# A change to a kernel

A Trainium2 kernel in raw Bass. Each change is traced through the code before it is run; then its result is given, and at the end why.

## The reference

~~~python
import numpy as np
import jax
import jax.numpy as jnp
def _softmax(x, axis=-1):
    return jax.nn.softmax(x, axis=axis)
def _gelu(x):
    return jax.nn.gelu(x, approximate=True)
def _silu(x):
    return jax.nn.silu(x)
def _sigmoid(x):
    return jax.nn.sigmoid(x)
def _layernorm(x, axis=-1, eps=1e-05):
    m = jnp.mean(x, axis=axis, keepdims=True)
    v = jnp.var(x, axis=axis, keepdims=True)
    return (x - m) / jnp.sqrt(v + eps)
def _scatter_add(tgt, idx, src, axis=0):
    return tgt.at[idx].add(src)
def _segment_sum(src, seg, n):
    return jax.ops.segment_sum(src, seg, n)
kernel_name = 'mk_cond_resid_d1_seqx_r8_a8d91d'
def setup_inputs(seed: int=0):
    np.random.seed(seed)
    _w = jnp.asarray
    def _rec_inputs():
        import jax
        import jax.numpy as jnp
        _rk = jax.random.key(seed)
        x = -0.000125 + 0.9999 * jax.random.normal(jax.random.fold_in(_rk, 1), (128, 32, 512), jnp.float32)
        _lenS = 32 - jax.random.randint(jax.random.fold_in(_rk, 7), (128,), 0, max(1, 32 // 4) + 1, jnp.int32)
        _lenS2 = 32 - jax.random.randint(jax.random.fold_in(_rk, 8), (128,), 0, max(1, 32 // 4) + 1, jnp.int32)
        itok_B_3_7 = jax.random.randint(jax.random.fold_in(_rk, 11), (128,), 3, 8, jnp.int32)
        return (x, itok_B_3_7)
    x, itok_B_3_7 = _rec_inputs()
    def _L0_cond_setup():
        import jax, jax.numpy as jnp
        import numpy as np
        MAX_LORAS, OUT, IN = (8, 512, 512)
        B, S = (4, 256)
        key = jax.random.key(seed)
        k1, k2, k3 = jax.random.split(key, 3)
        x = jax.random.normal(k1, (B, S, IN), dtype=jnp.float32)
        weight = jax.random.normal(k2, (MAX_LORAS, OUT, IN), dtype=jnp.float32) * 0.02
        adapter_ids = jax.random.randint(k3, (B,), 0, MAX_LORAS, dtype=jnp.int32)
        return {'x': x, 'weight': weight, 'adapter_ids': adapter_ids}
    _L0_cond_all = _L0_cond_setup()
    _L0_cond_in = {k: v for k, v in _L0_cond_all.items() if k in ('weight',)}
    del _L0_cond_all
    return {'x': x, 'itok_B_3_7': itok_B_3_7, 'L0_cond_weight': _L0_cond_in['weight']}
def reference(x, itok_B_3_7, L0_cond_weight):
    import jax
    import jax.numpy as jnp
    def _L0_cond_ref(x, weight, adapter_ids):
        import jax, jax.numpy as jnp
        import numpy as np
        MAX_LORAS, OUT, IN = (8, 512, 512)
        B, S = (4, 256)
        w = weight[adapter_ids]
        return jnp.einsum('bsi,boi->bso', x, w)
    x = x + _L0_cond_ref(x, L0_cond_weight, itok_B_3_7)
    return x
_drawn_inputs = setup_inputs
def setup_inputs(seed=0):
    import zlib
    import numpy as np
    out = dict(_drawn_inputs(seed))
    spreads = {}
    factors = {}
    for name, (base, spread) in spreads.items():
        noise = np.random.default_rng([zlib.crc32(name.encode()), seed]).standard_normal(out[name].shape)
        drawn = base * np.exp(spread * noise) if base else spread * noise
        out[name] = jnp.asarray(drawn.astype(out[name].dtype))
    for name, factor in factors.items():
        out[name] = (out[name] * factor).astype(out[name].dtype)
    return out
~~~

## The kernel

This version passes the check below. Lines that stand in the diff are not repeated here, as marked.

~~~python
from contextlib import ExitStack
import numpy as np
import concourse.bass as bass
from concourse import mybir
from concourse.alu_op_type import AluOpType as ALU
B, S, D, ADAPTERS = 128, 32, 512, 8
P = 128
SEQS = P // S
MIN_TILES = B // SEQS
MAX_TILES = (B + ADAPTERS * (SEQS - 1)) // SEQS
# ... lines 11 to 32 stand in the diff
        def sb(name, shape, dt):
            return ctx.enter_context(nc.sbuf_tensor(name, shape, dt))
        def ps(name, shape, dt):
            return ctx.enter_context(nc.psum_tensor(name, shape, dt))
        def sem(name):
            return ctx.enter_context(nc.semaphore(name))
        w_hi = sb("w_hi", [P, ADAPTERS, CHUNKS, D], f32r)
        w_lo = sb("w_lo", [P, ADAPTERS, CHUNKS, D], f32r)
        w_raw = [sb(f"w_raw{n}", [P, CHUNKS, D], f32) for n in range(W_BUFS)]
        x_raw = [sb(f"x_raw{n}", [P, SEQS, CHUNKS, S], f32) for n in range(X_BUFS)]
        xt_hi = [sb(f"xt_hi{n}", [P, CHUNKS, SEQS, S], f32r) for n in range(XT_BUFS)]
        xt_lo = [sb(f"xt_lo{n}", [P, CHUNKS, SEQS, S], f32r) for n in range(XT_BUFS)]
        out_tile = [sb(f"out_tile{n}", [P, D], f32) for n in range(OUT_BUFS)]
        row_of = sb("row_of", [P, MAX_TILES], i32)
        seq_of = sb("seq_of", [1, SLOTS], i32)
        spare = sb("spare", [1, TAIL_SLOTS], f32)
# ... lines 49 to 82 stand in the diff
        own_ready = sem("own_ready")
        counts_ready = sem("counts_ready")
        ranks_ready = sem("ranks_ready")
        slots_ready = sem("slots_ready")
        slots_summed = sem("slots_summed")
        seqs_ready = sem("seqs_ready")
        rows_ready = sem("rows_ready")
        tables_ready = sem("tables_ready")
        route_step = sem("route_step")
# ... lines 92 to 97 stand in the diff
        w_hi_ready = sem("w_hi_ready")
        w_lo_ready = sem("w_lo_ready")
# ... lines 100 to 112 stand in the diff
            else:
# ... lines 114 to 180 stand in the diff
            pool.wait_ge(identity_clean, 1)
# ... lines 182 to 188 stand in the diff
                    out=out_rows, out_offset=bass.IndirectOffsetOnAxis(ap=row_of[:, t:t + 1], axis=0),
# ... lines 190 to 202 stand in the diff
                if j >= W_BUFS:
# ... lines 204 to 253 stand in the diff
            def link(ins):
# ... lines 255 to 294 stand in the diff
                for c in range(chunks.start, chunks.stop):
                    wait_w_loaded(dve, j, c)
                nc.vector.tensor_tensor(diagonal, diagonal, identity[:, chunks, :], ALU.add).then_inc(w_plus_one, 1)
            def split_weight(j, c):
                dve.wait_ge(w_hi_ready, j * CHUNKS + c + 1)
                nc.vector.tensor_tensor(w_lo[:, j, c, :], w_raw[j % W_BUFS][:, c, :], w_hi[:, j, c, :].bitcast(f32),
                                        ALU.subtract).then_inc(w_lo_ready, 1)
            def split_x(t):
                dve.wait_ge(x_hi_ready, t + 1)
                nc.vector.tensor_tensor(xt_lo[t % XT_BUFS][:, :, :, :],
# ... lines 305 to 319 stand in the diff
                last = nc.vector.tensor_scalar(row_of[rows, :], by_place[rows, m, :], float(S),
# ... lines 321 to 371 stand in the diff
                    multiply(t, rank_of(t))
def kernel(**inputs):
    import concourse.bacc as bacc
    from concourse.bass_utils import run_bass_kernel_spmd
    x = np.asarray(inputs["x"])
    weight = np.asarray(inputs["L0_cond_weight"])
    x_t = np.zeros((B + 1, P, CHUNKS, S), x.dtype)
    x_t[:B] = x.reshape(B, S, CHUNKS, P).transpose(0, 3, 2, 1)
    w_t = np.ascontiguousarray(weight.reshape(ADAPTERS, D, CHUNKS, P).transpose(0, 3, 2, 1))
    arrays = {"in_x": x_t, "in_ids": np.ascontiguousarray(inputs["itok_B_3_7"]), "in_weight": w_t}
    nc = bacc.Bacc("TRN2", target_bir_lowering=False, num_devices=1)
    args = [nc.dram_tensor(name, a.shape, mybir.dt.from_np(a.dtype), kind="ExternalInput").ap()
            for name, a in arrays.items()]
    out = nc.dram_tensor("out", (B + TAIL_SLOTS, S, D), mybir.dt.float32, kind="ExternalOutput").ap()
    routed_adapter_kernel(nc, *args, out)
    result = run_bass_kernel_spmd(nc, [arrays], core_ids=[0])
    return np.asarray(result.results[0]["out"])[:B]
~~~

## The check

Each version is built for the chip and then run in the instruction-level simulator with its race detector on. The run must end, and the outputs must be finite and agree with the reference within bounds. A version can fail by a data race, a semaphore race, a deadlock, NaN or inf, wrong values, a read of memory that it has not written, or a refusal by the build. The simulator fills memory that was never written with NaN and refuses most reads of bytes that still belong to an earlier tile.

## Change 1, to the kernel above

~~~diff
--- before.py
+++ after.py
@@ -11,22 +11,28 @@
 SLOTS = SEQS * MAX_TILES
 CHUNKS = D // P
 X_BUFS = 6
-XT_BUFS = 3
+XT_BUFS = 4
 W_BUFS = 3
-OUT_BUFS = 4
-ROUND = MIN_TILES // ADAPTERS
-SP_STORES_FROM = MIN_TILES - ROUND
+OUT_BANKS = 4
+OUT_BUFS = 8
+LEAD = XT_BUFS - 1
+TAIL_FROM = 30
+PAIR = 2
 FIRST_SLOTS = 4 * SEQS
-WARM_UP = 30
+FIRST_ADAPTER = ADAPTERS - 1
+FIRST_KEY = 2048
+WARM = 2 * P
+WARM_UPS = (8, 5, 2, 28)
 NO_ROW = B * S
 NO_SEQ = B
-TAIL_SLOTS = SLOTS - SEQS * SP_STORES_FROM
+TAIL_SLOTS = SLOTS - SEQS * TAIL_FROM
 KEY = ADAPTERS
-MAX_KEY = MIN_TILES * KEY + ADAPTERS - 1
+MAX_KEY = B * KEY + ADAPTERS - 1 + FIRST_KEY
+IN_TABLE = "the table is written from slots that the program has counted itself, all below this bound"
 def routed_adapter_kernel(nc, x_t, ids, w_t, out):
     f32, f32r, bf16, i32 = (mybir.dt.float32, mybir.dt.float32r, mybir.dt.bfloat16, mybir.dt.int32)
     COPY = mybir.ActivationFunctionType.Copy
-    SP_ENGINE = mybir.EngineType.SP
+    SP_ENGINE, ACT_ENGINE = mybir.EngineType.SP, mybir.EngineType.Activation
     out_rows = out.rearrange("b s d -> (b s) d")
     ctx = ExitStack()
     with ctx:
@@ -49,34 +55,37 @@
         seq_to = sb("seq_to", [1, TAIL_SLOTS], i32)
         rank_of_tile = sb("rank_of_tile", [1, MAX_TILES], i32)
         tile_count = sb("tile_count", [1, 1], i32)
+        tail_count = sb("tail_count", [1, 1], i32)
         identity = sb("identity", [P, CHUNKS, P], f32)
         earlier = sb("earlier", [P, P], bf16)
-        ones = sb("ones", [P, P], bf16)
+        ones = sb("ones", [P, WARM], bf16)
+        eights = sb("eights", [P, P], bf16)
         adapter_no = sb("adapter_no", [P, ADAPTERS], f32)
-        slot_no = sb("slot_no", [P, SLOTS], f32)
+        key_base = sb("key_base", [1, ADAPTERS], bf16)
+        place_no = sb("place_no", [P, SLOTS], f32)
         seq_off = sb("seq_off", [P, P], bf16)
         row_in_seq = sb("row_in_seq", [P, 1], i32)
         row_base = sb("row_base", [P, 1], f32)
         ids_i = sb("ids_i", [P, 1], i32)
         is_own = sb("is_own", [P, ADAPTERS], bf16)
         tiles_i = sb("tiles_i", [P, ADAPTERS], i32)
-        key = sb("key", [P, ADAPTERS], f32)
         sorted_key = sb("sorted_key", [1, ADAPTERS], i32)
         masked = sb("masked", [P, ADAPTERS], f32)
         own_key = sb("own_key", [P, 1], f32)
         own_rank = sb("own_rank", [P, 1], f32)
         own_rank_b = sb("own_rank_b", [P, 1], bf16)
-        start_slot = sb("start_slot", [P, 1], f32)
-        slot = sb("slot", [P, 1], f32)
+        first_tile = sb("first_tile", [P, 1], f32)
+        place = sb("place", [P, 1], f32)
         in_slot = sb("in_slot", [P, SLOTS], bf16)
         tiles_f = sb("tiles_f", [1, 1], f32)
         warm = sb("warm", [1, 1], f32)
-        out_ps = [ps(f"out_ps{n}", [P, D], f32) for n in range(OUT_BUFS)]
-        count_ps = ps("count_ps", [P, 2, ADAPTERS], f32)
+        out_ps = [ps(f"out_ps{n}", [P, D], f32) for n in range(OUT_BANKS)]
+        count_ps = ps("count_ps", [P, 3, ADAPTERS], f32)
         slot_ps = ps("slot_ps", [P, SLOTS], f32)
-        rank_ps = ps("rank_ps", [1, MAX_TILES], f32)
-        warm_ps = ps("warm_ps", [P, P], f32)
-        counts, earlier_own = count_ps[:, 0, :], count_ps[:, 1, :]
+        table_ps = ps("table_ps", [1, FIRST_SLOTS + MAX_TILES], f32)
+        warm_ps = ps("warm_ps", [P, WARM], f32)
+        first_ps, rank_ps = table_ps[:, 0:FIRST_SLOTS], table_ps[:, FIRST_SLOTS:FIRST_SLOTS + MAX_TILES]
+        keys, counts, earlier_own = count_ps[:, 0, :], count_ps[:, 1, :], count_ps[:, 2, :]
         ids_loaded = sem("ids_loaded")
         constants_ready = sem("constants_ready")
         identity_clean = sem("identity_clean")
@@ -92,6 +101,7 @@
         x_loaded = [sem(f"x_loaded{n}") for n in range(X_BUFS)]
         w0_loaded = [sem(f"w0_loaded{c}") for c in range(CHUNKS)]
         w_loaded = [sem(f"w_loaded{n}") for n in range(W_BUFS)]
+        x0_half_ready = sem("x0_half_ready")
         x_hi_ready = sem("x_hi_ready")
         x_lo_ready = sem("x_lo_ready")
         w_plus_one = sem("w_plus_one")
@@ -100,13 +110,13 @@
         product_ready = sem("product_ready")
         out_copied = sem("out_copied")
         stored = [sem(f"stored{n}") for n in range(OUT_BUFS)]
-        tail_stored = [sem(f"tail_stored{n}") for n in range(OUT_BUFS)]
-        CONSTANTS = {"ones": 1, "adapter_no": 2, "earlier": 3, "slot_no": 4, "seq_off": 5, "row_in_seq": 6, "identity": 7}
+        tail_stored = sem("tail_stored")
+        all_stored = sem("all_stored")
+        CONSTANTS = {"ones": 1, "eights": 2, "adapter_no": 3, "key_base": 5, "earlier": 6, "place_no": 7, "seq_off": 8,
+                     "row_in_seq": 9, "identity": 10}
         def load_rank_0(eng, chunks):
-            a = eng.value_load(sorted_key[0:1, 0:1], min_val=0, max_val=MAX_KEY) & (KEY - 1)
             for c in chunks:
-                eng.dma_start(w_raw[0][:, c, :], w_t[bass.ds(a, 1), :, c, :].rearrange("a p o -> (a p) o")
-                              ).then_inc(w0_loaded[c], 16)
+                eng.dma_start(w_raw[0][:, c, :], w_t[FIRST_ADAPTER, :, c, :]).then_inc(w0_loaded[c], 16)
         def wait_w_loaded(eng, rank, c):
             if rank == 0:
                 eng.wait_ge(w0_loaded[c], 16)
@@ -114,67 +124,79 @@
                 loads_into_buffer = rank // W_BUFS + (rank % W_BUFS != 0)
                 eng.wait_ge(w_loaded[rank % W_BUFS], 16 * loads_into_buffer)
         def weight_steps(t):
-            rank, c = (t - 1) // CHUNKS + 1, (t - 1) % CHUNKS
-            return [(rank, c)] if 1 <= rank < ADAPTERS and t >= 1 else []
+            if t == 0:
+                return [(1, c) for c in range(CHUNKS)]
+            rank, c = (t - 1) // CHUNKS + 2, (t - 1) % CHUNKS
+            return [(rank, c)] if rank < ADAPTERS else []
+        def values_of(engine, table, columns, highest):
+            _, values = nc.values_load_multi_w_load_instructions(
+                table[0:1, columns], engines=[engine], min_val=0, max_val=highest,
+                skip_runtime_bounds_check_because=IN_TABLE)
+            return values
+        def load_x(eng, n, m, b):
+            eng.dma_start(x_raw[n][:, m, :, :], x_t[bass.ds(b, 1), :, :, :].rearrange("b p c r -> (b p) c r")
+                          ).then_inc(x_loaded[n], 16)
+        def store(eng, n, m, b):
+            eng.dma_start(out[bass.ds(b, 1), :, :].rearrange("b s d -> (b s) d"),
+                          out_tile[n][S * m:S * m + S, :]).then_inc(tail_stored, 16)
         def conditional(eng, t, tiles):
             return eng.If(tiles > t)
         block = ctx.enter_context(nc.Block())
         @block.sync
         def _(sp):
             sp.dma_start(ids_i[:, :], ids.rearrange("(b o) -> b o", o=1)).then_inc(ids_loaded, 16)
-            sp.wait_ge(ranks_ready, 1)
             load_rank_0(sp, (0, 1))
-            def seqs(table, t, highest):
-                _, values = nc.values_load_multi_w_load_instructions(
-                    table[0:1, SEQS * t:SEQS * t + SEQS], engines=[SP_ENGINE], min_val=0, max_val=highest)
-                return values
-            def load_x(t):
+            def load_tile(t, values):
                 n = t % X_BUFS
                 if t >= X_BUFS:
                     sp.wait_ge(x_lo_ready, t - X_BUFS + 1)
-                for m, b in enumerate(seqs(seq_of, t, NO_SEQ)):
-                    sp.dma_start(x_raw[n][:, m, :, :], x_t[bass.ds(b, 1), :, :, :].rearrange("b p c r -> (b p) c r")
-                                 ).then_inc(x_loaded[n], 16)
-            def store(t):
-                n = t % OUT_BUFS
-                values = seqs(seq_to, t - SP_STORES_FROM, B + TAIL_SLOTS - 1)
+                for m, b in enumerate(values):
+                    load_x(sp, n, m, b)
+            def load_pair(t):
+                values = values_of(SP_ENGINE, seq_of, slice(SEQS * t, SEQS * (t + PAIR)), NO_SEQ)
+                for i in range(PAIR):
+                    load_tile(t + i, values[SEQS * i:SEQS * i + SEQS])
+            sp.wait_ge(seqs_ready, 1)
+            first = values_of(SP_ENGINE, seq_of, slice(0, 2 * SEQS), NO_SEQ)
+            load_tile(0, first[0:2])
+            load_tile(1, first[SEQS:2 * SEQS])
+            load_pair(2)
+            sp.wait_ge(seqs_ready, 2)
+            for t in range(FIRST_SLOTS // SEQS, MIN_TILES, PAIR):
+                load_pair(t)
+            sp.wait_ge(tables_ready, 2)
+            tiles = sp.value_load(tile_count[0:1, 0:1], min_val=MIN_TILES, max_val=MAX_TILES)
+            for t in range(MIN_TILES, MAX_TILES):
+                with conditional(sp, t, tiles):
+                    load_tile(t, values_of(SP_ENGINE, seq_of, slice(SEQS * t, SEQS * t + SEQS), NO_SEQ))
+            def store_tile(t):
+                at = SEQS * (t - TAIL_FROM)
+                values = values_of(SP_ENGINE, seq_to, slice(at, at + 2), B + TAIL_SLOTS - 1)
                 sp.wait_ge(out_copied, t + 1)
                 for m, b in enumerate(values):
-                    sp.dma_start(out[bass.ds(b, 1), :, :].rearrange("b s d -> (b s) d"),
-                                 out_tile[n][S * m:S * m + S, :]).then_inc(tail_stored[n], 16)
-            sp.wait_ge(seqs_ready, 1)
-            for t in range(FIRST_SLOTS // SEQS):
-                load_x(t)
-            sp.wait_ge(seqs_ready, 2)
-            sp.wait_ge(tables_ready, 1)
-            for t in range(FIRST_SLOTS // SEQS, MIN_TILES):
-                load_x(t)
-            tiles = sp.value_load(tile_count[0:1, 0:1], min_val=MIN_TILES, max_val=MAX_TILES)
-            for t in range(SP_STORES_FROM, MAX_TILES):
-                if t + ROUND < MAX_TILES:
-                    with conditional(sp, t + ROUND, tiles):
-                        load_x(t + ROUND)
-                if t < MIN_TILES:
-                    store(t)
-                else:
-                    with conditional(sp, t, tiles):
-                        store(t)
-            for t in range(MIN_TILES - OUT_BUFS, MIN_TILES):
-                sp.wait_ge(tail_stored[t % OUT_BUFS], 16 * SEQS * ((t - SP_STORES_FROM) // OUT_BUFS + 1))
+                    store(sp, t % OUT_BUFS, m, b)
+            for t in range(TAIL_FROM, MIN_TILES):
+                store_tile(t)
             for t in range(MIN_TILES, MAX_TILES):
                 with conditional(sp, t, tiles):
-                    sp.wait_ge(tail_stored[t % OUT_BUFS], 16 * SEQS * ((t - SP_STORES_FROM) // OUT_BUFS + 1))
+                    store_tile(t)
+            tail_tiles = sp.value_load(tail_count[0:1, 0:1], min_val=MIN_TILES - TAIL_FROM, max_val=MAX_TILES - TAIL_FROM)
+            sp.wait_ge(tail_stored, tail_tiles * (16 * SEQS))
+            sp.sem_inc(all_stored, 1)
         @block.gpsimd
         def _(pool):
             def iota(out_, pattern, base, per_partition):
                 nc.gpsimd.iota(out_, pattern, base=base, channel_multiplier=per_partition,
                                allow_small_or_imprecise_dtypes=True).then_inc(constants_ready, 1)
             nc.gpsimd.memset(ones[:, :], 1.0).then_inc(constants_ready, 1)
+            nc.gpsimd.memset(eights[:, :], float(KEY)).then_inc(constants_ready, 1)
             iota(adapter_no[:, :], [[1, ADAPTERS]], 0, 0)
-            pool.wait_ge(constants_ready, CONSTANTS["ones"])
-            nc.gpsimd.affine_select(out=earlier[:, :], in_=ones[:, :], compare_op=ALU.is_ge, fill=0.0,
+            iota(key_base[:, :], [[1, ADAPTERS]], 0, 0)
+            pool.wait_ge(constants_ready, CONSTANTS["key_base"] - 1)
+            nc.gpsimd.memset(key_base[:, FIRST_ADAPTER:FIRST_ADAPTER + 1], float(FIRST_KEY)).then_inc(constants_ready, 1)
+            nc.gpsimd.affine_select(out=earlier[:, :], in_=ones[:, 0:P], compare_op=ALU.is_ge, fill=0.0,
                                     base=-1, pattern=[[1, P]], channel_multiplier=-1).then_inc(constants_ready, 1)
-            iota(slot_no[:, :], [[1, SLOTS]], 0, 0)
+            iota(place_no[:, :], [[1, SLOTS]], 0, 0)
             iota(seq_off[:, :], [[0, P]], -B, 1)
             nc.gpsimd.iota(row_in_seq[:, :], [[0, 1]], base=0, channel_multiplier=1).then_inc(constants_ready, 1)
             nc.gpsimd.memset(identity[:, :, :], 0.0).then_inc(identity_clean, 1)
@@ -182,7 +204,7 @@
             nc.gpsimd.affine_select(out=identity[:, :, :], in_=identity[:, :, :], compare_op=ALU.not_equal, fill=1.0,
                                     base=0, pattern=[[0, CHUNKS], [-1, P]], channel_multiplier=1).then_inc(constants_ready, 1)
             pool.wait_ge(rows_ready, 1)
-            for t in range(SP_STORES_FROM):
+            for t in range(TAIL_FROM):
                 n = t % OUT_BUFS
                 pool.wait_ge(out_copied, t + 1)
                 nc.gpsimd.indirect_dma_start(
@@ -190,13 +212,15 @@
                     in_=out_tile[n][:, :], in_offset=None,
                     bounds_check=NO_ROW - 1, oob_is_err=False).then_inc(stored[n], 16)
             for n in range(OUT_BUFS):
-                pool.wait_ge(stored[n], 16 * (SP_STORES_FROM // OUT_BUFS))
+                pool.wait_ge(stored[n], 16 * ((TAIL_FROM - 1 - n) // OUT_BUFS + 1))
         @block.scalar
         def _(act):
+            load_rank_0(act, (2, 3))
             act.wait_ge(constants_ready, CONSTANTS["ones"])
             nc.scalar.activation(warm[:, :], ones[0:1, 0:1], COPY)
-            act.wait_ge(ranks_ready, 1)
-            load_rank_0(act, (2, 3))
+            act.wait_ge(seqs_ready, 1)
+            for m, b in enumerate(values_of(ACT_ENGINE, seq_of, slice(2, SEQS), NO_SEQ)):
+                load_x(act, 0, m + 2, b)
             def load_rank(j):
                 n = j % W_BUFS
                 k = act.value_load(sorted_key[0:1, j:j + 1], min_val=0, max_val=MAX_KEY)
@@ -204,50 +228,64 @@
                     act.wait_ge(w_lo_ready, (j - W_BUFS) * CHUNKS + CHUNKS)
                 act.dma_start(w_raw[n][:, :, :], w_t[bass.ds(k & (KEY - 1), 1), :, :, :].rearrange("a p c o -> (a p) c o"),
                               cond=k >= KEY if j >= W_BUFS else None, max_dma_last_dim=4 * D).then_inc(w_loaded[n], 16)
+            def x_hi_part(t, chunks):
+                return nc.scalar.activation(xt_hi[t % XT_BUFS][:, chunks, :, :],
+                                            x_raw[t % X_BUFS][:, :, chunks, :].rearrange("p m c r -> p c m r"), COPY)
             def split_x(t):
                 act.wait_ge(x_loaded[t % X_BUFS], 16 * SEQS * (t // X_BUFS + 1))
                 if t >= XT_BUFS:
                     act.wait_ge(product_ready, t - XT_BUFS + 1)
-                nc.scalar.activation(xt_hi[t % XT_BUFS][:, :, :, :],
-                                     x_raw[t % X_BUFS][:, :, :, :].rearrange("p m c r -> p c m r"),
-                                     COPY).then_inc(x_hi_ready, 1)
+                if t == 0:
+                    x_hi_part(t, slice(0, CHUNKS // 2)).then_inc(x0_half_ready, 1)
+                    x_hi_part(t, slice(CHUNKS // 2, CHUNKS)).then_inc(x_hi_ready, 1)
+                else:
+                    x_hi_part(t, slice(0, CHUNKS)).then_inc(x_hi_ready, 1)
             def split_weight(j, c):
                 act.wait_ge(w_plus_one, j + CHUNKS if j else c + 1)
                 nc.scalar.activation(w_hi[:, j, c, :], w_raw[j % W_BUFS][:, c, :], COPY).then_inc(w_hi_ready, 1)
             def copy_out(t):
                 n = t % OUT_BUFS
                 act.wait_ge(product_ready, t + 1)
-                before = t - OUT_BUFS
-                if 0 <= before < SP_STORES_FROM:
-                    act.wait_ge(stored[n], 16 * (before // OUT_BUFS + 1))
-                elif before >= SP_STORES_FROM:
-                    act.wait_ge(tail_stored[n], 16 * SEQS * ((before - SP_STORES_FROM) // OUT_BUFS + 1))
-                nc.scalar.activation(out_tile[n][:, :], out_ps[n][:, :], COPY).then_inc(out_copied, 1)
+                if t >= OUT_BUFS:
+                    act.wait_ge(stored[n], 16 * (t // OUT_BUFS))
+                nc.scalar.activation(out_tile[n][:, :], out_ps[t % OUT_BANKS][:, :], COPY).then_inc(out_copied, 1)
+            def copy_out_and_store(t):
+                at = SEQS * (t - TAIL_FROM)
+                values = values_of(ACT_ENGINE, seq_to, slice(at + 2, at + SEQS), B + TAIL_SLOTS - 1)
+                copy_out(t)
+                act.wait_ge(out_copied, t + 1)
+                for m, b in enumerate(values):
+                    store(act, t % OUT_BUFS, m + 2, b)
             split_weight(0, 0)
             split_weight(0, 1)
+            split_weight(0, 2)
             split_x(0)
-            split_weight(0, 2)
             split_weight(0, 3)
+            act.wait_ge(ranks_ready, 1)
             load_rank(1)
             split_x(1)
+            split_x(2)
             load_rank(2)
-            for t in range(MIN_TILES - 2):
-                split_x(t + 2)
+            for t in range(MIN_TILES - LEAD):
+                split_x(t + LEAD)
                 for j, c in weight_steps(t):
                     split_weight(j, c)
                 copy_out(t)
-                if t % ROUND == 0 and t // ROUND + 2 < ADAPTERS and t:
-                    load_rank(t // ROUND + 2)
+                if t % CHUNKS == 1 and t // CHUNKS + W_BUFS < ADAPTERS:
+                    load_rank(t // CHUNKS + W_BUFS)
+            act.wait_ge(tables_ready, 2)
             tiles = act.value_load(tile_count[0:1, 0:1], min_val=MIN_TILES, max_val=MAX_TILES)
-            for t in range(MIN_TILES - 2, MAX_TILES):
-                if t + 2 < MAX_TILES:
-                    with conditional(act, t + 2, tiles):
-                        split_x(t + 2)
-                if t < MIN_TILES:
+            for t in range(MIN_TILES - LEAD, MAX_TILES):
+                if t + LEAD < MAX_TILES:
+                    with conditional(act, t + LEAD, tiles):
+                        split_x(t + LEAD)
+                if t < TAIL_FROM:
                     copy_out(t)
+                elif t < MIN_TILES:
+                    copy_out_and_store(t)
                 else:
                     with conditional(act, t, tiles):
-                        copy_out(t)
+                        copy_out_and_store(t)
         @block.vector
         def _(dve):
             steps = [0]
@@ -255,40 +293,34 @@
                 steps[0] += 1
                 ins.then_inc(route_step, 1)
                 dve.wait_ge(route_step, steps[0])
+            first, rest = slice(0, FIRST_SLOTS), slice(FIRST_SLOTS, SLOTS)
             dve.wait_ge(constants_ready, CONSTANTS["row_in_seq"])
             link(nc.vector.tensor_scalar(row_in_seq[:, :], row_in_seq[:, :], S - 1, None, ALU.bitwise_and))
             link(nc.vector.tensor_scalar(row_base[:, :], row_in_seq[:, :], float(NO_ROW), None, ALU.add))
+            link(nc.vector.tensor_scalar(place_no[:, :], place_no[:, :], 1.0 / SEQS, None, ALU.mult))
             dve.wait_ge(ids_loaded, 16)
             nc.vector.tensor_scalar(is_own[:, :], adapter_no[:, :], ids_i[:, 0:1], None, ALU.is_equal).then_inc(own_ready, 1)
             dve.wait_ge(counts_ready, 1)
-            link(nc.vector.tensor_scalar(tiles_i[:, :], counts, 1.0 / SEQS, 0.375, ALU.mult, ALU.add))
-            link(nc.vector.scalar_tensor_tensor(out=key[:, :], in0=tiles_i[:, :], scalar=float(KEY),
-                                                in1=adapter_no[:, :], op0=ALU.mult, op1=ALU.add))
-            nc.vector.max(sorted_key[0:1, :], key[0:1, :]).then_inc(ranks_ready, 1)
-            link(nc.vector.tensor_tensor_reduce(out=masked[:, :], in0=key[:, :], in1=is_own[:, :], scale=1.0,
-                                                scalar=0.0, op0=ALU.mult, op1=ALU.add, accum_out=own_key[:, 0:1]))
-            link(nc.vector.tensor_scalar(masked[:, :], key[:, :], own_key[:, 0:1], None, ALU.is_gt))
-            link(nc.vector.tensor_tensor_reduce(out=key[:, :], in0=masked[:, :], in1=tiles_i[:, :], scale=float(SEQS),
-                                                scalar=0.0, op0=ALU.mult, op1=ALU.add, accum_out=start_slot[:, 0:1]))
-            link(nc.vector.tensor_tensor_reduce(out=key[:, :], in0=earlier_own, in1=is_own[:, :], scale=1.0,
-                                                scalar=start_slot[:, 0:1], op0=ALU.mult, op1=ALU.add,
-                                                accum_out=slot[:, 0:1]))
-            nc.vector.tensor_scalar(in_slot[:, :], slot_no[:, :], slot[:, 0:1], None, ALU.is_equal).then_inc(slots_ready, 1)
+            nc.vector.tensor_tensor_reduce(out=masked[:, :], in0=keys, in1=is_own[:, :], scale=1.0,
+                                           scalar=0.0, op0=ALU.mult, op1=ALU.add, accum_out=own_key[:, 0:1]
+                                           ).then_inc(route_step, 1)
+            nc.vector.tensor_scalar(tiles_i[:, :], counts, 1.0 / SEQS, 0.375, ALU.mult, ALU.add).then_inc(route_step, 1)
+            steps[0] += 2
+            dve.wait_ge(route_step, steps[0])
+            link(nc.vector.scalar_tensor_tensor(out=masked[:, :], in0=keys, scalar=own_key[:, 0:1], in1=tiles_i[:, :],
+                                                op0=ALU.is_gt, op1=ALU.mult, accum_out=first_tile[:, 0:1]))
+            link(nc.vector.tensor_tensor_reduce(out=masked[:, :], in0=earlier_own, in1=is_own[:, :], scale=1.0 / SEQS,
+                                                scalar=first_tile[:, 0:1], op0=ALU.mult, op1=ALU.add,
+                                                accum_out=place[:, 0:1]))
+            for columns in (first, rest):
+                nc.vector.tensor_scalar(in_slot[:, columns], place_no[:, columns], place[:, 0:1], None,
+                                        ALU.is_equal).then_inc(slots_ready, 1)
+            dve.wait_ge(slots_summed, 1)
+            nc.vector.tensor_scalar(seq_of[0:1, first], first_ps, float(NO_SEQ), None,
+                                    ALU.add).then_inc(seqs_ready, 1)
+            link(nc.vector.tensor_scalar(masked[:, :], keys, own_key[:, 0:1], None, ALU.is_gt))
             link(nc.vector.tensor_reduce(out=own_rank[:, :], in_=masked[:, :], axis=mybir.AxisListType.X, op=ALU.add))
             nc.vector.tensor_copy(own_rank_b[:, :], own_rank[:, :]).then_inc(slots_ready, 1)
-            dve.wait_ge(slots_summed, 1)
-            for columns in (slice(0, FIRST_SLOTS), slice(FIRST_SLOTS, SLOTS)):
-                nc.vector.tensor_scalar(seq_of[0:1, columns], slot_ps[0:1, columns], float(NO_SEQ), None,
-                                        ALU.add).then_inc(seqs_ready, 1)
-            tail = slice(SLOTS - TAIL_SLOTS, SLOTS)
-            link(nc.vector.scalar_tensor_tensor(out=spare[0:1, :], in0=slot_ps[0:1, tail], scalar=0.0,
-                                                in1=slot_no[0:1, 0:TAIL_SLOTS], op0=ALU.is_ge, op1=ALU.mult))
-            link(nc.vector.scalar_tensor_tensor(out=seq_to[0:1, :], in0=slot_ps[0:1, tail], scalar=float(B),
-                                                in1=spare[0:1, :], op0=ALU.add, op1=ALU.add))
-            link(nc.vector.tensor_reduce(out=tiles_f[0:1, :], in_=tiles_i[0:1, :], axis=mybir.AxisListType.X, op=ALU.add))
-            nc.vector.tensor_copy(tile_count[0:1, :], tiles_f[0:1, :]).then_inc(tables_ready, 1)
-            dve.wait_ge(slots_summed, 2)
-            nc.vector.tensor_copy(rank_of_tile[0:1, :], rank_ps[0:1, :]).then_inc(tables_ready, 1)
             def add_one(j, chunks):
                 diagonal = w_raw[j % W_BUFS][:, :, :].rearrange("p c (k o) -> p (c k) o", o=P)[
                     :, chunks.start * (CHUNKS + 1):(chunks.stop - 1) * (CHUNKS + 1) + 1:CHUNKS + 1, :]
@@ -305,15 +337,17 @@
                                         x_raw[t % X_BUFS][:, :, :, :].rearrange("p m c r -> p c m r"),
                                         xt_hi[t % XT_BUFS][:, :, :, :].bitcast(f32), ALU.subtract).then_inc(x_lo_ready, 1)
             dve.wait_ge(constants_ready, CONSTANTS["identity"])
-            add_one(0, slice(0, 1))
-            add_one(0, slice(1, 2))
+            for c in range(CHUNKS):
+                add_one(0, slice(c, c + 1))
+            dve.wait_ge(slots_summed, 3)
+            nc.vector.tensor_copy(rank_of_tile[0:1, :], rank_ps).then_inc(tables_ready, 1)
             split_weight(0, 0)
+            nc.vector.max(sorted_key[0:1, :], count_ps[0:1, 0, :]).then_inc(ranks_ready, 1)
+            split_weight(0, 1)
+            split_weight(0, 2)
             split_x(0)
-            add_one(0, slice(2, 3))
-            split_weight(0, 1)
-            add_one(0, slice(3, 4))
-            split_weight(0, 2)
             split_weight(0, 3)
+            nc.vector.tensor_scalar(seq_of[0:1, rest], slot_ps[0:1, rest], float(NO_SEQ), None, ALU.add).then_inc(seqs_ready, 1)
             by_place = slot_ps[:, :].rearrange("p (t m) -> p m t", m=SEQS)
             for m in range(SEQS):
                 rows = slice(S * m, S * m + S)
@@ -321,51 +355,81 @@
                                                row_base[rows, 0:1], ALU.mult, ALU.add)
             last.then_inc(rows_ready, 1)
             split_x(1)
-            for t in range(MIN_TILES - 2):
-                split_x(t + 2)
+            tail = slice(SLOTS - TAIL_SLOTS, SLOTS)
+            link(nc.vector.scalar_tensor_tensor(out=spare[0:1, :], in0=slot_ps[0:1, tail], scalar=0.0,
+                                                in1=place_no[0:1, 0:TAIL_SLOTS], op0=ALU.is_ge, op1=ALU.mult))
+            link(nc.vector.tensor_scalar(spare[0:1, :], spare[0:1, :], float(SEQS), float(B), ALU.mult, ALU.add))
+            link(nc.vector.tensor_tensor(seq_to[0:1, :], slot_ps[0:1, tail], spare[0:1, :], ALU.add))
+            link(nc.vector.tensor_reduce(out=tiles_f[0:1, :], in_=tiles_i[0:1, :], axis=mybir.AxisListType.X, op=ALU.add))
+            link(nc.vector.tensor_scalar(tail_count[0:1, :], tiles_f[0:1, :], -float(TAIL_FROM), None, ALU.add))
+            nc.vector.tensor_copy(tile_count[0:1, :], tiles_f[0:1, :]).then_inc(tables_ready, 1)
+            split_x(2)
+            for t in range(MIN_TILES - LEAD):
+                split_x(t + LEAD)
                 for j, c in weight_steps(t):
                     if c == 0:
                         add_one(j, slice(0, CHUNKS))
                     split_weight(j, c)
+            dve.wait_ge(tables_ready, 2)
             tiles = dve.value_load(tile_count[0:1, 0:1], min_val=MIN_TILES, max_val=MAX_TILES)
             for t in range(MIN_TILES, MAX_TILES):
                 with conditional(dve, t, tiles):
                     split_x(t)
         @block.tensor
         def _(pe):
+            def keep_warm(count):
+                for _ in range(count):
+                    nc.tensor.matmul(warm_ps[:, :], ones[:, 0:P], ones[:, :], start=True, stop=True)
+            pe.wait_ge(constants_ready, CONSTANTS["ones"])
+            keep_warm(WARM_UPS[0])
             pe.wait_ge(constants_ready, CONSTANTS["earlier"])
+            nc.tensor.matmul(keys, ones[0:1, 0:P], key_base[:, :], start=True, stop=False)
             pe.wait_ge(own_ready, 1)
-            nc.tensor.matmul(counts, ones[:, :], is_own[:, :], start=True, stop=True)
+            nc.tensor.matmul(keys, eights[:, :], is_own[:, :], start=False, stop=True)
+            nc.tensor.matmul(counts, ones[:, 0:P], is_own[:, :], start=True, stop=True)
             nc.tensor.matmul(earlier_own, earlier[:, :], is_own[:, :], start=True, stop=True).then_inc(counts_ready, 1)
+            keep_warm(WARM_UPS[1])
             pe.wait_ge(constants_ready, CONSTANTS["seq_off"])
             pe.wait_ge(slots_ready, 1)
+            nc.tensor.matmul(first_ps, seq_off[:, 0:1], in_slot[:, 0:FIRST_SLOTS], start=True, stop=True
+                             ).then_inc(slots_summed, 1)
+            pe.wait_ge(slots_ready, 2)
             nc.tensor.matmul(slot_ps[:, :], seq_off[:, :], in_slot[:, :], start=True, stop=True).then_inc(slots_summed, 1)
-            pe.wait_ge(slots_ready, 2)
-            nc.tensor.matmul(rank_ps[0:1, :], own_rank_b[:, :], in_slot[:, :].rearrange("b (t m) -> b m t", m=SEQS)[:, 0, :],
+            keep_warm(WARM_UPS[2])
+            pe.wait_ge(slots_ready, 3)
+            nc.tensor.matmul(rank_ps, own_rank_b[:, :], in_slot[:, :].rearrange("b (t m) -> b m t", m=SEQS)[:, 0, :],
                              start=True, stop=True).then_inc(slots_summed, 1)
-            for _ in range(WARM_UP):
-                nc.tensor.matmul(warm_ps[:, :], ones[:, :], earlier[:, :], start=True, stop=True)
+            keep_warm(WARM_UPS[3])
             def multiply(t, rank):
-                n, k = t % OUT_BUFS, t % XT_BUFS
-                pe.wait_ge(x_lo_ready, t + 1)
-                if t >= OUT_BUFS:
-                    pe.wait_ge(out_copied, t - OUT_BUFS + 1)
+                n, k = t % OUT_BANKS, t % XT_BUFS
+                def product(c, left, right, start, stop):
+                    return nc.tensor.matmul(out_ps[n][:, :], left[k][:, c, :, :].rearrange("p m r -> p (m r)"),
+                                            right[:, bass.ds(rank, 1), c, :].rearrange("p a o -> p (a o)"),
+                                            start=start, stop=stop)
+                if t >= OUT_BANKS:
+                    pe.wait_ge(out_copied, t - OUT_BANKS + 1)
                 if t:
                     pe.wait_ge(w_lo_ready, rank * CHUNKS + CHUNKS)
+                    pe.wait_ge(x_hi_ready, t + 1)
                 for c in range(CHUNKS):
                     if t == 0:
-                        pe.wait_ge(w_lo_ready, c + 1)
-                    for i, (left, right) in enumerate(((xt_hi, w_hi), (xt_hi, w_lo), (xt_lo, w_hi))):
-                        last = nc.tensor.matmul(out_ps[n][:, :], left[k][:, c, :, :].rearrange("p m r -> p (m r)"),
-                                                right[:, bass.ds(rank, 1), c, :].rearrange("p a o -> p (a o)"),
-                                                start=(c == 0 and i == 0), stop=(c == CHUNKS - 1 and i == 2))
+                        pe.wait_ge(w_lo_ready, rank * CHUNKS + (c + 1))
+                        if c == 0:
+                            pe.wait_ge(x0_half_ready, 1)
+                        elif c == CHUNKS // 2:
+                            pe.wait_ge(x_hi_ready, 1)
+                    product(c, xt_hi, w_hi, c == 0, False)
+                    product(c, xt_hi, w_lo, False, False)
+                pe.wait_ge(x_lo_ready, t + 1)
+                for c in range(CHUNKS):
+                    last = product(c, xt_lo, w_hi, False, c == CHUNKS - 1)
                 last.then_inc(product_ready, 1)
             def rank_of(t):
                 return pe.value_load(rank_of_tile[0:1, t:t + 1], min_val=0, max_val=ADAPTERS - 1)
-            multiply(0, 0)
+            pe.wait_ge(tables_ready, 1)
+            for t in range(MIN_TILES):
+                multiply(t, rank_of(t))
             pe.wait_ge(tables_ready, 2)
-            for t in range(1, MIN_TILES):
-                multiply(t, rank_of(t))
             tiles = pe.value_load(tile_count[0:1, 0:1], min_val=MIN_TILES, max_val=MAX_TILES)
             for t in range(MIN_TILES, MAX_TILES):
                 with conditional(pe, t, tiles):
~~~

### Trace

1. The diff in order.
 - Constants: XT_BUFS 3→4, OUT_BUFS 4→8 with OUT_BANKS 4, TAIL_FROM 30, FIRST_ADAPTER 7, new KEY arithmetic.
 - Buffers: `key_base`, `eights`, `tail_count`, `place_no`, wider `ones`; PSUM `count_ps` gains `keys`, and `table_ps` holds `first_ps` and `rank_ps`.
 - Semaphores: `x0_half_ready`, one `tail_stored`, `all_stored`, eight `stored`.
 - SP: pair loads, half of the tail stores, one final wait on a register value.
 - Pool: new constant order, indirect stores for t<30.
 - ACT: loads half of x tile 0, splits that tile in two, stores half of the tail tiles.
 - DVE: routing by `keys` and `place`, startup reordered.
 - PE: keep_warm, K=1 seed matmul, xt_lo products last.

2. Space. SBUF per partition: w_hi and w_lo 131072, w_raw 24576, x_raw 12288, xt_hi and xt_lo 16384, out_tile 16384, identity 2048, which is 202752. Smaller tables: place_no 608, seq_of 608, ones 512, in_slot 304, earlier, eights and seq_off 768, row_of and rank_of_tile 304, spare and seq_to 256, the rest below 400. The sum is near 206500 bytes, perhaps 1 KiB more with padding. The Trainium skill's SBUF page gives about 208 KiB usable (212992), so about 5 KiB or more remains. PSUM keeps eight tensors: four out banks and count, slot, table, warm, one per bank; the old kernel also had eight.

3. Constants order on Pool. ones 1, eights 2, adapter_no 3, key_base iota 4; then `pool.wait_ge(constants_ready, CONSTANTS["key_base"] - 1)` is 4, so the memset of column 7 follows the iota and makes 5. earlier 6, place_no 7, seq_off 8, row_in_seq 9, identity 10. These match the dictionary. PE waits 6 before reading `key_base` and `eights`; DVE waits 9 before scaling `place_no` in place.

4. Accumulation in `count_ps`. Could another start clear the bits of `keys` midway? The K=1 matmul has start=True; the next matmul in that bank is `keys` with start=False, and only then come `counts` and `earlier_own` with start=True. The Trainium skill's PSUM page says first_mm clears bits, not data, so finished `keys` values survive. DVE waits `counts_ready` 1, on the last matmul of the four.

5. Routing values. keys = a + 8·count for a<7 and 2048 + 8·count for adapter 7. The largest other key is 8·128+6=1030, so adapter 7 is always rank 0 and keys are distinct. bf16 holds 0..6, 8 and 2048 exactly. `k & 7` for rank 0 would give 0, but `load_rank` runs only for j≥1, and rank 0 uses `w_t[FIRST_ADAPTER, :, c, :]`. place = tiles ahead + earlier/4; place_no = slot/4; equality is exact. `first_tile` comes from `scalar_tensor_tensor` with `accum_out`; a sum is what the code needs, and the Trainium skill does not say which fold that builder uses. The printed lines show nothing against it.

6. DVE hazards. The first reduce and `tiles_i` each add to `route_step`, steps rise by 2, and the wait follows before `own_key` or `tiles_i` is read. `masked` is rewritten only after links. Each of those instructions reads PSUM through one tensor input only.

7. `table_ps` bank shared by `first_ps` and `rank_ps`. Could PE write rank_ps while DVE reads first_ps? PE waits `slots_ready` 3, raised by `own_rank_b`, which DVE issues after the `seq_of` read of first_ps and two linked operations. DVE is strict FIFO, so the read is over. In return, DVE reads rank_ps after `slots_summed` 3. `slot_ps` is read only after 3 as well.

8. Startup cycle check. SP loads tiles 0..3 from 16 slots after `seqs_ready` 1; ACT loads m=2,3 of tile 0 after the same wait. x_loaded[0] gets 2·16+2·16=64, which is the wait; the next use (t=6) loads only after `x_lo_ready` 1 and waits 128. ACT runs w_hi 0,1,2, x 0, w_hi 3, then waits `ranks_ready`. DVE raises that after w_lo 0, which needs only w_hi 0. DVE's split_x(0) and w_lo 3 need ACT work issued before or independent of that wait. `seqs_ready` 2 then releases SP for tile 4. No cycle.

9. Tile 0 on PE: `x0_half_ready` covers chunks 0 and 1, `x_hi_ready` 1 covers 2 and 3, and `w_lo_ready` rank·4+c+1 covers the weights, since w_lo follows w_hi. Later tiles wait x_hi t+1, w_lo for the whole rank, and x_lo t+1 before the last four products.

10. Steady state. At ACT iteration t: split_x(t+3) needs product_ready t, already met by copy_out(t-1). Weight steps give rank 1 at t=0, rank 2 over t=1..4, rank r finished at 4(r-1). Does a tile ever need a rank later than that? Ranks 1.. descend by count; with k tiles for rank 0, rank r starts at or after k+(r-1)(32-k)/7, which is at least 4(r-1). `load_rank(3)` at t=1 precedes its use at t=5 and waits w_lo_ready 4; `load_rank(4)` at t=5 waits 8, met from iteration 0; rank 7 loads at t=17 and is used at 21..24. Progress holds.

11. Buffer reuse. xt with four buffers: x_hi(t) waits product_ready t-3, so tile t-4 is done; x_lo follows x_hi. out_ps: PE at t waits out_copied t-3, the copy of t-4. out_tile: copy_out(t) waits `stored[n]` ≥ 16·(t//8). t=8: 16, the store of tile 0. t=37: n=5, Pool stores 5, 13, 21, 29, so 64 is reached. The largest reused predecessor is 29, below TAIL_FROM, so no tail tile's buffer is rewritten. Pool's last waits: n=5 gives 4, n=6 gives (23)//8+1=3 for 6, 14, 22.

12. Tail. seq_to: a filled slot gives seq-128+128; an empty one gives 128+i with i<32, inside out's 160 sequences and distinct. Links order spare, seq_to, tiles_f and tail_count before `tile_count` raises tables_ready to 2, which SP and ACT await. Could `tail_stored` be met by the wrong mix of SP and ACT increments? Each tile adds 4·16=64 and the only wait is tail_tiles·64, the whole total, so every store must have landed. ACT waits out_copied t+1 before its own DMA reads the tile. SP's conditional loads of 32..37 wait x_lo_ready up to 32, and no engine depends on SP's stores, so placing stores after loads is safe. No one waits on `all_stored`.

13. Weighing. The riskiest new access is the out_tile reuse across Pool and tail stores, closed by `act.wait_ge(stored[n], 16 * (t // OUT_BUFS))` with t at most 37. Remaining doubt lies in builder details such as the accum_out fold and the register waits. No race, cycle or wrong value follows from the lines, so the version is expected to pass.

Verdict before the run: it passes the check (chance of passing: 83 in 100).

### Result

The version passed the check. It also gave the right result on a Trainium2 chip.

## Why change 1 passed

A near version failed with a data race:

~~~text
PsumBankConflict: PSUM bank conflict (core 0): DVE READ(slot_ps) and the earlier PE WRITE(slot_ps) both use PSUM bank 5, partitions 0-31, and nothing orders them: the earlier instruction is PE instruction #19 and engine DVE is only synchronized with PE instructions through #18.
Prior Instruction I-2446 :  PE Matmult wait:S[slots_ready]>=2 out=[dt.float32@slot_ps_set+16:[[152, 128], [1, 136]]] in=[dt.bfloat16@in_slot_set+16:[[152, 128], [1, 136]], dt.bfloat16@seq_off_set:[[128, 128], [1, 128]]] start_tensor_calc=True stop_tensor_calc=True tile_size=(128, 128) tile_position=(0, 0)  update:S[slots_summed]++1
[cut]
~~~

From that version to this one (the hunks that bear on the fault; one other is left out):

~~~diff
--- before.py
+++ after.py
@@ -83,6 +83,7 @@
         count_ps = ps("count_ps", [P, 3, ADAPTERS], f32)
         slot_ps = ps("slot_ps", [P, SLOTS], f32)
-        rank_ps = ps("rank_ps", [1, MAX_TILES], f32)
+        table_ps = ps("table_ps", [1, FIRST_SLOTS + MAX_TILES], f32)
         warm_ps = ps("warm_ps", [P, WARM], f32)
+        first_ps, rank_ps = table_ps[:, 0:FIRST_SLOTS], table_ps[:, FIRST_SLOTS:FIRST_SLOTS + MAX_TILES]
         keys, counts, earlier_own = count_ps[:, 0, :], count_ps[:, 1, :], count_ps[:, 2, :]
         ids_loaded = sem("ids_loaded")
@@ -316,5 +317,5 @@
                                         ALU.is_equal).then_inc(slots_ready, 1)
             dve.wait_ge(slots_summed, 1)
-            nc.vector.tensor_scalar(seq_of[0:1, first], slot_ps[0:1, first], float(NO_SEQ), None,
+            nc.vector.tensor_scalar(seq_of[0:1, first], first_ps, float(NO_SEQ), None,
                                     ALU.add).then_inc(seqs_ready, 1)
             link(nc.vector.tensor_scalar(masked[:, :], keys, own_key[:, 0:1], None, ALU.is_gt))
@@ -390,11 +391,12 @@
             keep_warm(WARM_UPS[1])
             pe.wait_ge(constants_ready, CONSTANTS["seq_off"])
-            for n, columns in enumerate((slice(0, FIRST_SLOTS), slice(FIRST_SLOTS, SLOTS))):
-                pe.wait_ge(slots_ready, n + 1)
-                nc.tensor.matmul(slot_ps[:, columns], seq_off[:, :], in_slot[:, columns], start=True, stop=True
-                                 ).then_inc(slots_summed, 1)
+            pe.wait_ge(slots_ready, 1)
+            nc.tensor.matmul(first_ps, seq_off[:, 0:1], in_slot[:, 0:FIRST_SLOTS], start=True, stop=True
+                             ).then_inc(slots_summed, 1)
+            pe.wait_ge(slots_ready, 2)
+            nc.tensor.matmul(slot_ps[:, :], seq_off[:, :], in_slot[:, :], start=True, stop=True).then_inc(slots_summed, 1)
             keep_warm(WARM_UPS[2])
             pe.wait_ge(slots_ready, 3)
-            nc.tensor.matmul(rank_ps[0:1, :], own_rank_b[:, :], in_slot[:, :].rearrange("b (t m) -> b m t", m=SEQS)[:, 0, :],
+            nc.tensor.matmul(rank_ps, own_rank_b[:, :], in_slot[:, :].rearrange("b (t m) -> b m t", m=SEQS)[:, 0, :],
                              start=True, stop=True).then_inc(slots_summed, 1)
             keep_warm(WARM_UPS[3])
~~~

The change splits the slot sums into an early part, which SP needs for its first loads, and a full part. The easiest place to break is DVE's early read after `dve.wait_ge(slots_summed, 1)`, because PE's next matmul waits only for `slots_ready` 2, and DVE raises that before the read.

In the near version both matmuls wrote `slot_ps`, and DVE read `slot_ps[0:1, first]`. The columns were disjoint, but the bank was the same. The message names that pair: PE's write to `slot_ps` with `slots_ready>=2`, and DVE's read of `slot_ps` in bank 5, partitions 0-31, with DVE synchronized only through PE instruction #18. The rule, in the message and in the Trainium skill's PSUM page, is that two engines must be ordered per bank and 32-partition quadrant, whatever the columns.

Here `nc.tensor.matmul(first_ps, seq_off[:, 0:1], in_slot[:, 0:FIRST_SLOTS], start=True, stop=True` writes `table_ps`, so the full `slot_ps` matmul no longer shares a bank with the early read. The other tenant of that bank, `rank_ps`, is written after `pe.wait_ge(slots_ready, 3)`. DVE raises the third increment after the `first_ps` read and two linked steps. `slot_ps` itself is read only after `dve.wait_ge(slots_summed, 3)`.

The trace in hindsight. The forecast was right. Step 7 decided it: it asked about PE writing the `table_ps` bank during DVE's read, closed it by `slots_ready` 3, and noted that `slot_ps` is read only after `slots_summed` 3. It did not say that the separate bank is what frees the second slot matmul from the early read.

Step 10's "rank 1 at t=0, rank 2 over t=1..4, rank r finished at 4(r-1)" holds when recounted from `weight_steps`: rank 7 has t=21..24 and ends at 24. 

The result settles the doubt about the `accum_out` fold in steps 5 and 13, and about the register waits, for this run's inputs.

To carry over. When one matmul is split so that another engine can read the first part early, check that the later part is written to another PSUM bank or 32-partition quadrant, or waits for that read; disjoint columns of one bank and quadrant do not separate the two engines.
